# A change to a kernel

A Trainium2 kernel in raw Bass. Each change is traced through the code before it is run; then its result is given, and at the end why.

## The inputs

From the reference program:

~~~python
kernel_name = 'mk_conv_seq_d2_conv_nchw64_r2_2a6a9c'
~~~

The reference program's inputs, by name, type and shape:

~~~text
x: float32 [8, 32, 128, 128]
L0_conv_conv_w: float32 [72, 32]
L0_conv_bn_gamma: float32 [72]
L0_conv_bn_beta: float32 [72]
L0_conv_bn_mean: float32 [72]
L0_conv_bn_var: float32 [72]
L0_conv_lamb_l: float32 [32]
L0_conv_lamb_h: float32 [32]
L0_conv_inside_all: float32 [32, 1, 1]
L1_conv_w1: float32 [32, 32, 20, 20]
~~~

## The kernel

This version passes the check below. Parts that the changes do not touch are left out, as marked.

~~~python
from contextlib import ExitStack
import numpy as np
import concourse.bass as bass
from concourse import mybir
N, C, H = 8, 32, 128
MODES = 20
GROUPS, TAPS = 8, 9
J, Q, S = 4, 3, 2
SQ = S * Q
IDX = SQ + 2
FN = 32
YC = 2 * FN
KT = TAPS + 1
KROWS = GROUPS * TAPS + 2
KPAD = 80
PLANE = SQ * MODES
NB1 = MODES + 1
WIDE = SQ * NB1
ND, NA, NB = 2 * WIDE, 3 * SQ * 8, 4 * WIDE
NTAB = ND + NA + NB
NTERM = 9
HALF = 33
NW = 2 * HALF
NF = MODES + 1
TRIPLES = 12
BPAD = 32
REACH = 4
LOWER = 12
O_LT = 0
O_RU = 2 * YC
O_BAS = O_RU + 4 * FN
O_BT = O_BAS + 3 * WIDE
O_TW = O_BT + N * N
O_LH = O_TW + NW
O_TURN = O_LH + 3 * H
NC128 = O_TURN + S * Q * C
P_A, P_B = 0, C
P_ONE = 2 * C
P_GAMMA, P_BETA, P_MEAN, P_VAR = (P_ONE + 1 + i for i in range(4))
NPAR = P_VAR + 1
def frequency(s, j, q):
    a = min(Q * j + q, MODES // 2)
    return a if s == 0 else (MODES - a) % MODES
def column(s, b):
    return b if s == 0 else (MODES - b) % MODES
def gaussian():
    k = np.exp(-0.5 * np.arange(-REACH, REACH + 1, dtype=np.float32) ** 2)
    return (k / k.sum()).astype(np.float64)
def channel_order():
    return np.arange(C).reshape(2, C // 4, 2).transpose(0, 2, 1).reshape(-1)
def blur_matrix(n):
    k = gaussian()
    m = np.zeros((n, n))
    for o in range(n):
        for i in range(2 * REACH + 1):
            m[o, min(max(o + i - REACH, 0), n - 1)] += k[i]
    return m
def constants():
    th = 2 * np.pi / H
# ... lines 60 to 64 left out
    basis = np.zeros((3, S, Q, NB1))
# ... lines 66 to 115 left out
    taps = np.concatenate([d.reshape(KT, J, ND), f.reshape(KT, J, NA), e.reshape(KT, J, NB)], 2)
    kept = np.concatenate([np.arange(HALF), np.arange(H - HALF, H)])
    tw = np.zeros((2, 2, BPAD, H))
    for b in range(MODES):
        tw[0, 0, b], tw[0, 1, b] = np.cos(th * h * b), -np.sin(th * h * (b + 1))
        tw[1, 0, b], tw[1, 1, b] = -np.sin(th * h * b), -np.cos(th * h * (b + 1))
    rows = blur_matrix(H)
    tw = (tw.reshape(128, H) @ rows.T)[:, kept] * (0.5 / (H * H))
    tw[:, HALF] = 0
    lh = np.zeros((3, 128, H))
    for s in range(3):
        for a in range(MODES + 1):
            lh[s, s * NF + a] = rows @ np.cos(th * h * a)
            lh[s, 64 + s * NF + a] = rows @ np.sin(th * h * a)
    wide = np.zeros((128, NC128), np.float32)
    order = np.arange(C).reshape(C // 2, 2).T.reshape(-1)
    lt = lt.reshape(H // 2, 2, YC).reshape(H // 2, -1)
    wide[:, O_LT:O_RU] = np.concatenate([lt, lt])
    wide[:, O_RU:O_BAS] = ru.reshape(H, -1)
    wide[:, O_BAS:O_BT] = basis.reshape(1, -1)
    wide[:, O_BT:O_TW] = blur_matrix(N).T.reshape(1, -1)
    wide[:, O_TW:O_LH] = tw
    wide[:, O_LH:O_TURN] = lh.reshape(3, 128, H // 2, 2).transpose(1, 0, 3, 2).reshape(128, -1)
    for s in range(S):
        for q in range(Q):
            at = O_TURN + (s * Q + (q if s == 0 else Q - 1 - q)) * C
            wide[q * C:(q + 1) * C, at:at + C] = blur_matrix(C).T[:, order]
    table = np.zeros((KPAD, J * NTAB), np.float32)
    table[:KROWS] = taps.reshape(KT, -1)[[*range(TAPS)] * GROUPS + [TAPS, TAPS // 2]]
    return wide, table
def hartley_conv_kernel(nc, x, wide, taps_table, params, conv_wt, mix_w, out):
    fp32 = mybir.dt.float32
    ALU = mybir.AluOpType
    ACT = mybir.ActivationFunctionType
    AX = mybir.AxisListType
    UNITS = 2
    HC = C // 2
    G1 = 8
    NG1 = C // G1
    def view(ap, *dims):
        return bass.AP(tensor=ap.tensor, offset=ap.offset, ap=[ap.ap[0], *[list(d) for d in dims]])
    def from_(n, least):
        return not isinstance(n, int) or n >= least
    ctx = ExitStack()
    with ctx:
        def sb(name, shape):
            return ctx.enter_context(nc.sbuf_tensor(name, shape, fp32))
        def sem(name):
            return ctx.enter_context(nc.semaphore(name))
        x_ring = sb("x_ring", [128, 2, C // 2, 2, H])
        k_wide = sb("k_wide", [128, NC128])
        table = sb("table", [KPAD, J * NTAB])
        par = sb("par", [KPAD, NPAR])
        conv_sb = sb("conv_sb", [C, GROUPS * TAPS])
        w_sb = sb("w_sb", [128, S * Q * MODES, C])
        y_sb = sb("y_sb", [128, 2, C, 2, FN])
        data = sb("data", [128, 2, IDX, 2, FN])
# ... lines 173 to 182 left out
        idle = sb("idle", [128, 256])
        mixin = sb("mixin", [128, Q * MODES, J, 3, N])
        mixed = sb("mixed", [Q * C, N, S * J, BPAD])
        modes = sb("modes", [128, 2, (C + 2) * NF + 1])
        cols = sb("cols", [128, 2, TRIPLES, NW])
        rows = sb("rows", [128, 2, C // 2, 2, H])
        ps = ctx.enter_context(nc.psum_tensor("ps", [128, 8, 512], fp32))
        consts_in, params_in, table_in, rest_in = map(
            sem, ("consts_in", "params_in", "table_in", "rest_in"))
        weights_in = sem("weights_in")
# ... lines 193 to 199 left out
        zeroed, mixin_dve, mixin_act, mix_done, mixed_act, mixed_dve = map(
            sem, ("zeroed", "mixin_dve", "mixin_act", "mix_done", "mixed_act", "mixed_dve"))
        gaps_zero, turned, modes_act, modes_dve, t_done, cols_act, cols_dve = map(
            sem, ("gaps_zero", "turned", "modes_act", "modes_dve", "t_done", "cols_act", "cols_dve"))
        f_done, rows_act, rows_dve = map(sem, ("f_done", "rows_act", "rows_dve"))
        out_done = [sem(f"out_done{i}") for i in range(2)]
        B_DATA, B_LF, B_COEF = 4, 5, 6
        B_T, B_F = 3, (5, 6, 7)
        B_TURN, B_MIX = 1, 5
        F_LINKS = 7
        WPART = S * Q * MODES // 8
        def const(offset, *dims):
            return view(k_wide[:, offset:offset + 1], *dims)
        block = ctx.enter_context(nc.Block())
        CHUNKS = [(s, r, 6 if s == 0 else 5) for s in range(3) for r in range(2)]
        PLACED = (1, 1, 2, 2, 3, 3)
        ROUND = 3
        @block.sync
        def _(sp):
            row_pairs = x.rearrange("n (k g) h w -> n k (g h w)", g=2).rearrange("n k (q e) -> n q k e", e=2 * H)
            def load(n, g):
                u = n % 2
                if n >= 2:
                    sp.wait_ge(s1_done, (n - 2) * NG1 + g + 1)
                cut = slice(g * G1 // 2, (g + 1) * G1 // 2)
                sp.dma_start(x_ring[:, u, cut, :, :].rearrange("q k r w -> q k (r w)"), row_pairs[n, :, cut, :]
                             ).then_inc(x_in[u * NG1 + g], 16)
            def load_table(j):
                sp.dma_start(table[:, j * NTAB:(j + 1) * NTAB], taps_table[:, j * NTAB:(j + 1) * NTAB]
                             ).then_inc(table_in, 16)
            def load_weights(piece):
                cut = slice(piece * WPART, (piece + 1) * WPART)
                sp.dma_start(w_sb[:, cut, :], mix_w[:, cut, :]).then_inc(weights_in, 16)
            sp.dma_start(k_wide[:, 0:O_BAS], wide[:, 0:O_BAS]).then_inc(consts_in, 16)
            for g in range(NG1):
                load(0, g)
            sp.dma_start(par[:, :], params).then_inc(params_in, 16)
            sp.dma_start(conv_sb[:, :], conv_wt).then_inc(params_in, 16)
            for g in range(NG1):
                load(1, g)
                load_table(g)
            sp.dma_start(k_wide[:, O_BAS:O_TW], wide[:, O_BAS:O_TW]).then_inc(basis_in, 16)
            for n in range(2, N):
                for g in range(NG1):
                    load(n, g)
                    if n in (3, 4):
                        load_weights((n - 3) * NG1 + g)
                if n == 5:
                    sp.dma_start(k_wide[:, O_TW:], wide[:, O_TW:]).then_inc(rest_in, 16)
            by_pair = out.rearrange("n (k g) h w -> n k (g h w)", g=2).rearrange("n k (q e) -> n q k e", e=2 * H)
            def store(n, u):
                for s in range(3):
                    sp.wait_ge(rows_act, n * ROUND + PLACED[2 * s])
                    sp.wait_ge(rows_dve, n * ROUND + PLACED[2 * s])
                    pairs = by_pair[bass.ds(n, 1), :, s:HC:3, :].rearrange("a q k e -> q (a k) e")
                    sp.dma_start(pairs, rows[:, u, s:HC:3, :, :].rearrange("q k r w -> q k (r w)")
                                 ).then_inc(out_done[u], 16)
            for n in range(2):
                store(n, n)
            with sp.Fori(1, N // 2) as it:
                for u in range(2):
                    store(it * 2 + u, u)
            for u in range(2):
                sp.wait_ge(out_done[u], 48 * (N // 2))
        @block.tensor
        def _(pe):
            def keep_busy(count):
                for _ in range(count):
                    nc.tensor.matmul(ps[:, 0, 0:256], idle[:, 0:128], idle[:, :], start=True, stop=True)
            def stage1(n, g):
# ... lines 270 to 274 left out
                for r in range(2):
                    for side in range(2):
                        for odd in range(2):
                            half = slice(odd * 64, odd * 64 + 64)
                            last = nc.tensor.matmul(
# ... lines 280 to 282 left out
                                start=(r == 0), stop=(r == 1))
                last.then_inc(s1_done, 1)
            def stage2(n):
                pe.wait_ge(y_ready, (n + 1) * UNITS)
                if n:
                    pe.wait_ge(data_out, n)
                for part in range(2):
                    for side in range(2):
                        for j in range(J):
                            last = nc.tensor.matmul(
# ... lines 293 to 295 left out
                                start=(side == 0), stop=(side == 1))
                last.then_inc(s2_done, 1)
            def filter_logits(n):
                if n == 0:
                    pe.wait_ge(params_in, 32)
                else:
                    pe.wait_ge(tanh_done, n)
                pe.wait_ge(data_out, n + 1)
                nc.tensor.matmul(ps[0:GROUPS * TAPS, B_LF, 0:1], conv_sb[:, :], data[0:C, n % 2, 0, 0, 0:1],
                                 start=True, stop=True).then_inc(lf_done, 1)
            def coefficients(n):
                if n == 0:
# ... lines 308 to 310 left out
                pe.wait_ge(kb_done, n + 1)
                for bank, lo, size in ((0, 0, ND + NA), (1, ND + NA, NB)):
                    for j in range(J):
                        at = j * NTAB + lo
                        last = nc.tensor.matmul(ps[32 * j:32 * j + 32, B_COEF + bank, 0:size],
                                                kb[0:KROWS, n % 2, :], table[0:KROWS, at:at + size],
                                                start=True, stop=True)
                last.then_inc(coef_done, 1)
            pe.wait_ge(idle_ready, 1)
            keep_busy(3)
# ... lines 321 to 343 left out
            for b in range(MODES):
# ... lines 345 to 351 left out
                if b % 8 == 7 or b == MODES - 1:
                    last.then_inc(mix_done, 1)
            def turn(n):
                if from_(n, 1):
                    pe.wait_ge(modes_act, n)
                    pe.wait_ge(modes_dve, n)
                for s in range(S):
                    for j in range(J):
                        here = [q for q in range(Q) if (Q * j + q <= MODES // 2 if s == 0
                                                        else 0 < Q * j + q < MODES // 2)]
                        a = Q * j + here[0] if s == 0 else MODES - (Q * j + here[-1])
                        first = here[0] if s == 0 else Q - 1 - here[-1]
                        size = len(here) * C
                        for quad in range(4):
                            to = a + quad % 2
                            bank, slot = (0, to) if to < LOWER else (1, to - LOWER)
                            last = nc.tensor.matmul(
                                ps[32 * quad:32 * quad + 32, B_TURN + bank, slot * C:slot * C + size],
                                mixed[:, n, s * J + j, :],
                                k_wide[0:Q * C, O_TURN + (s * Q + first) * C:O_TURN + (s * Q + first) * C + size],
                                start=True, stop=True)
                last.then_inc(turned, 1)
            def await_modes(n):
                pe.wait_ge(modes_act, n + 1)
                pe.wait_ge(modes_dve, n + 1)
                if from_(n, 1):
                    pe.wait_ge(cols_act, n)
                    pe.wait_ge(cols_dve, n)
            def to_columns(n, u):
                for t in range(TRIPLES):
                    first = t // 6 * HC + t % 6 * 3
                    for half in (slice(0, 64), slice(64, 128)):
                        last = nc.tensor.matmul(ps[half, B_T + t // 6, (t % 6) * NW:(t % 6 + 1) * NW],
                                                modes[half, u, first * NF:first * NF + 64],
                                                k_wide[half, O_TW:O_TW + NW], start=True, stop=True)
                    if t in (5, TRIPLES - 1):
                        last.then_inc(t_done, 1)
            def to_rows(n, u, part, next_columns=False):
                if part == 0:
                    pe.wait_ge(cols_act, n + 1)
                    pe.wait_ge(cols_dve, n + 1)
                for k in range(3 * part, 3 * part + 3):
                    s, r, nt = CHUNKS[k]
                    if k >= 3:
                        pe.wait_ge(rows_dve if k % 2 == 0 else rows_act, n * ROUND + PLACED[k - 3])
                    elif from_(n, 1):
                        pe.wait_ge(rows_dve if k % 2 == 0 else rows_act, (n - 1) * ROUND + PLACED[k + 3])
                    if k == 2 and next_columns:
                        await_modes(n + 1)
                    for g in range(2):
                        last = nc.tensor.matmul(ps[64 * g:64 * g + 64, B_F[k % 3], 0:nt * NW],
                                                const(O_LH + s * H + r * H // 2, (1, H // 2)),
                                                cols[:, u, 6 * g:6 * g + nt, :], start=True, stop=True)
                    last.then_inc(f_done, 1)
            keep_busy(2)
            pe.wait_ge(gaps_zero, 1)
            pe.wait_ge(mixed_dve, 1)
            pe.wait_ge(mixed_act, 1)
            turn(0)
            keep_busy(2)
            await_modes(0)
            to_columns(0, 0)
            turn(1)
            for n in range(N):
                to_rows(n, n % 2, 0, next_columns=n + 1 < N)
                if n + 1 < N:
                    to_columns(n + 1, (n + 1) % 2)
                if n + 2 < N:
                    turn(n + 2)
                to_rows(n, n % 2, 1)
        def place_modes(copy, bank, u):
            lo, size = (0, LOWER) if bank == 0 else (LOWER, NF - LOWER)
            return copy(view(modes[:, u, lo:lo + 1], (NF, C), (1, size)),
                        view(ps[:, B_TURN + bank, 0:1], (1, C), (C, size)))
        def place_rows(copy, k, u):
            s, r, nt = CHUNKS[k]
            return copy(view(rows[:, u, s, r, 0:1], (3 * 2 * H, nt), (H - HALF, 2), (1, HALF)),
                        view(ps[:, B_F[k % 3], 0:1], (NW, nt), (HALF, 2), (1, HALF)))
        def unmix(copy, bank):
            b0, nb = bank * 8, min(8, MODES - bank * 8)
            copy(view(mixed[:, 0, 0, b0:b0 + 1], (BPAD, J), (S * J * BPAD, N), (1, nb)),
                 view(ps[0:Q * C, B_MIX + bank, 0:1], (2 * N, J), (1, N), (2 * J * N, nb)))
            skip = 0
            if bank == 0:
                skip = 1
                copy(view(mixed[:, 0, J, 0:1], (BPAD, J), (S * J * BPAD, N)),
                     view(ps[0:Q * C, B_MIX, N:N + 1], (2 * N, J), (1, N)))
            first, at = MODES - b0 - skip, N + skip * 2 * J * N
            return copy(view(mixed[:, 0, J, first:first + 1], (BPAD, J), (S * J * BPAD, N), (-1, nb - skip)),
                        view(ps[0:Q * C, B_MIX + bank, at:at + 1], (2 * N, J), (1, N), (2 * J * N, nb - skip)))
        def place_parts(copy, j):
            part = slice(C * j, C * j + C)
            return copy(view(mixin[part, 0, j, 0, 0:1], (N, 2), (J * 3 * N, Q * MODES), (1, N)),
                        view(acc[part, 0, 0:1], (Q * MODES, 2), (1, Q * MODES), (PLANE, N)))
        def place_minus_odd(j):
            part = slice(C * j, C * j + C)
            return nc.scalar.mul(view(mixin[part, 0, j, 2, 0:1], (J * 3 * N, Q * MODES), (1, N)),
                                 view(acc[part, 0, 0:1], (1, Q * MODES), (PLANE, N)), -1.0)
        @block.scalar
        def _(act):
            def taps(n):
                act.wait_ge(lf_done, n + 1)
                if n == 0:
                    act.wait_ge(gains_done, 2)
                nc.scalar.activation(tap_tanh[0:GROUPS * TAPS, n % 2:n % 2 + 1], ps[0:GROUPS * TAPS, B_LF, 0:1],
                                     ACT.Tanh, bias=bn[0:GROUPS * TAPS, 4:5], scale=bn[0:GROUPS * TAPS, 3:4]
                                     ).then_inc(tanh_done, 1)
                act.wait_ge(tanh_done, n + 1)
                if n >= 2:
                    act.wait_ge(coef_done, n - 1)
                nc.scalar.activation(kb[0:KROWS, n % 2, :], tap_gain[0:KROWS, :], ACT.Copy,
                                     scale=tap_tanh[0:KROWS, n % 2:n % 2 + 1]).then_inc(kb_done, 1)
            act.wait_ge(setup, 2)
            nc.scalar.activation(bn[:, 1:2], bn[:, 0:1], ACT.Sqrt).then_inc(root_done, 1)
            for n in range(N):
                taps(n)
            act.wait_ge(last_share, 1)
            act.wait_ge(zeroed, 2)
            for j in range(J):
                last = place_minus_odd(j)
            last.then_inc(mixin_act, 1)
            act.wait_ge(mix_done, 1)
            unmix(nc.scalar.copy, 0)
            act.wait_ge(mix_done, 3)
            unmix(nc.scalar.copy, 2).then_inc(mixed_act, 1)
            def modes_step(n, u):
                act.wait_ge(turned, n + 1)
                if from_(n, 2):
                    act.wait_ge(t_done, n * 2 - 2)
                place_modes(nc.scalar.copy, 0, u).then_inc(modes_act, 1)
            def cols_step(n, u):
                act.wait_ge(t_done, n * 2 + 1)
                nc.scalar.copy(cols[:, u, 0:6, :], ps[:, B_T, 0:6 * NW]).then_inc(cols_act, 1)
            def rows_step(n, u, it, chunks):
                if from_(it, 1) and chunks[0] < 3:
                    act.wait_ge(out_done[u], it * 48)
                for k in chunks:
                    act.wait_ge(f_done, n * 6 + k + 1)
                    place_rows(nc.scalar.copy, k, u).then_inc(
                        rows_act, 1)
            def write_step(n, u, it):
                rows_step(n, u, it, (0, 2))
                cols_step(n + 1, 1 - u)
                modes_step(n + 2, u)
                rows_step(n, u, it, (4,))
            modes_step(0, 0)
            cols_step(0, 0)
            modes_step(1, 1)
            for n in (0, 1):
                write_step(n, n, 0)
            with act.Fori(1, N // 2 - 1) as it:
                for u in range(2):
                    write_step(it * 2 + u, u, it)
            rows_step(N - 2, 0, N // 2 - 1, (0, 2))
            cols_step(N - 1, 1)
            rows_step(N - 2, 0, N // 2 - 1, (4,))
            rows_step(N - 1, 1, N // 2 - 1, (0, 2, 4))
        @block.vector
        def _(dve):
            tt, tr = nc.vector.tensor_tensor, nc.vector.tensor_reduce
            nc.vector.memset(idle[:, :], 0.5).then_inc(idle_ready, 1)
            def prepare():
                col = lambda at: par[:, at:at + 1]
                nc.vector.memset(tap_tanh[:, :], 1.0).then_inc(setup, 1)
                dve.wait_ge(params_in, 32)
                nc.vector.tensor_scalar(bn[:, 0:1], col(P_VAR), 1e-5, None, ALU.add).then_inc(setup, 1)
                nc.vector.scalar_tensor_tensor(tap_gain[:, :], par[:, P_A:P_A + C], col(P_ONE), par[:, P_B:P_B + C],
                                               op0=ALU.add, op1=ALU.mult).then_inc(gains_done, 1)
                dve.wait_ge(root_done, 1)
                nc.vector.reciprocal(bn[:, 2:3], bn[:, 1:2]).then_inc(setup, 1)
                dve.wait_ge(setup, 3)
                tt(bn[:, 0:1], col(P_GAMMA), bn[:, 2:3], ALU.mult).then_inc(setup, 1)
# ... lines 524 to 528 left out
            def turn_y(n, unit):
                dve.wait_ge(s1_done, n * NG1 + 2 * unit + 2)
                if n >= 2 and unit == 0:
                    dve.wait_ge(s2_done, n - 1)
                half = C // 2
                nc.vector.transpose(
                    view(y_sb[:, n % 2, unit * half, 0, 0:1], (1, half * YC)),
                    view(ps[:, 2 * unit, 0:1], (1, half * YC))).then_inc(y_ready, 1)
            def turn_data(n):
                dve.wait_ge(s2_done, n + 1)
                if n >= 2:
                    dve.wait_ge(lf_done, n - 1)
                nc.vector.transpose(
                    view(data[:, n % 2, 0, 0, 0:1], (FN, 2), (2 * FN, IDX), (1, FN)),
                    view(ps[:, B_DATA, 0:1], (C * IDX, 2), (1, IDX), (IDX, C))).then_inc(data_out, 1)
            def combine_products(m):
                entry = lambda i, part, f, *dims: view(data[:, m % 2, i, part, f:f + 1], *dims)
# ... lines 546 to 550 left out
                tt(view(prod_a[:, 0, 4:5], (8, 3 * SQ), (2, 2), (1, 2)),
                   entry(SQ, 0, NB1, (0, 3 * SQ), (2 * FN, 2), (1, 2)),
                   low(ND + 4, (8, 3 * SQ), (2, 2), (1, 2)), ALU.mult).then_inc(f_step, 1)
                if m:
                    dve.wait_ge(parts_done, m)
# ... lines 556 to 558 left out
                tt(view(terms[:, 2, 0:1], (WIDE, 4), (NB1, SQ), (1, NB1)),
                   entry(SQ, 0, 0, (FN, 4), (0, SQ), (1, NB1)),
                   view(ps[:, B_COEF + 1, 0:1], (WIDE, 4), (NB1, SQ), (1, NB1)), ALU.mult).then_inc(coef_used, 1)
            def combine_edges(m):
                base = m * F_LINKS
                dve.wait_ge(f_step, base + 1)
                tr(coef_a[:, :], prod_a[:, :, :], AX.X, ALU.add).then_inc(f_step, 1)
                dve.wait_ge(f_step, base + 2)
                tt(view(terms[:, 6, 0:1], (NB1, 3 * SQ), (1, NB1)), view(coef_a[:, 0:1], (1, 3 * SQ), (0, NB1)),
                   const(O_BAS, (NB1, 3 * SQ), (1, NB1)), ALU.mult).then_inc(f_step, 1)
            def combine_sum(m):
                base = m * F_LINKS
# ... lines 571 to 585 left out
                for part, op in ((0, ALU.subtract), (1, ALU.add)):
                    last = tt(view(parts[:, m % 2, part, 0:1], (MODES, Q), (1, MODES)), low, high, op)
                last.then_inc(parts_done, 1)
            turn_y(0, 0)
            turn_y(0, 1)
# ... lines 591 to 613 left out
            for k in np.flatnonzero(share):
                last = nc.vector.scalar_tensor_tensor(
                    acc[:, int(k), :], view(parts[:, 1, 0, 0:1], (1, PLANE)), float(share[k]), acc[:, int(k), :],
                    op0=ALU.mult, op1=ALU.add)
            last.then_inc(last_share, 1)
            dve.wait_ge(last_share, 1)
            dve.wait_ge(zeroed, 2)
            for j in range(J):
                last = place_parts(nc.vector.tensor_copy, j)
            last.then_inc(mixin_dve, 1)
            for quad in range(4):
                bank, slot = (1, NF - 1 - LOWER) if quad % 2 == 0 else (0, 0)
                last = nc.vector.memset(ps[32 * quad:32 * quad + 32, B_TURN + bank, slot * C:slot * C + C], 0.0)
            last.then_inc(gaps_zero, 1)
            dve.wait_ge(mix_done, 2)
            unmix(nc.vector.tensor_copy, 1).then_inc(mixed_dve, 1)
            def modes_step(n, u):
                dve.wait_ge(turned, n + 1)
                if from_(n, 2):
                    dve.wait_ge(t_done, n * 2 - 2)
                place_modes(nc.vector.tensor_copy, 1, u).then_inc(modes_dve, 1)
            def cols_step(n, u):
                dve.wait_ge(t_done, n * 2 + 2)
                nc.vector.tensor_copy(cols[:, u, 6:TRIPLES, :],
                                      ps[:, B_T + 1, 0:(TRIPLES - 6) * NW]).then_inc(cols_dve, 1)
            def rows_step(n, u, it, chunks):
                if from_(it, 1) and chunks[0] < 3:
                    dve.wait_ge(out_done[u], it * 48)
                for k in chunks:
                    dve.wait_ge(f_done, n * 6 + k + 1)
                    place_rows(nc.vector.tensor_copy, k, u).then_inc(
                        rows_dve, 1)
            def write_step(n, u, it):
                rows_step(n, u, it, (1,))
                cols_step(n + 1, 1 - u)
                modes_step(n + 2, u)
                rows_step(n, u, it, (3, 5))
            modes_step(0, 0)
            cols_step(0, 0)
            modes_step(1, 1)
            for n in (0, 1):
                write_step(n, n, 0)
            with dve.Fori(1, N // 2 - 1) as it:
                for u in range(2):
                    write_step(it * 2 + u, u, it)
            rows_step(N - 2, 0, N // 2 - 1, (1,))
            cols_step(N - 1, 1)
            rows_step(N - 2, 0, N // 2 - 1, (3, 5))
            rows_step(N - 1, 1, N // 2 - 1, (1, 3, 5))
        @block.gpsimd
        def _(pool):
            tt = nc.gpsimd.tensor_tensor
            nc.gpsimd.memset(mixin[:, :, :, :, :], 0.0)
            nc.gpsimd.memset(mixed[:, :, :, :], 0.0).then_inc(zeroed, 1)
            nc.gpsimd.memset(modes[:, :, :], 0.0)
            nc.gpsimd.memset(rows[:, :, :, :, :], 0.0).then_inc(zeroed, 1)
            pool.wait_ge(basis_in, 16)
            def spread_step(n, u):
                pool.wait_ge(parts_done, n + 1)
                lo = max(n - REACH, 0) if isinstance(n, int) else 0
                src = view(parts[:, u, 0, 0:1], (0, N - lo), (1, PLANE))
                weight = view(k_wide[:, bass.ds(n * N + (O_BT + lo), 1)], (1, N - lo), (0, PLANE))
                if not from_(n, 1):
                    tt(acc[:, :, :], src, weight, ALU.mult).then_inc(acc_done, 1)
                    return
                pool.wait_ge(acc_done, n)
                tt(spread[:, lo:, :], src, weight, ALU.mult).then_inc(spread_done, 1)
                pool.wait_ge(spread_done, n)
                tt(acc[:, lo:, :], acc[:, lo:, :], spread[:, lo:, :], ALU.add).then_inc(acc_done, 1)
            spread_step(0, 0)
            with pool.Fori(0, N // 2 - 2) as it:
                for m, u in ((it * 2 + 1, 1), (it * 2 + 2, 0)):
                    spread_step(m, u)
            spread_step(N - 3, 1)
            spread_step(N - 2, 0)
def kernel(**inputs):
    import concourse.bacc as bacc
    from concourse.bass_utils import run_bass_kernel_spmd
    wide, table = constants()
# ... lines 693 to 703 left out
        at, own = slice(g * TAPS, (g + 1) * TAPS), slice(g * C // GROUPS, (g + 1) * C // GROUPS)
# ... lines 705 to 713 left out
    for at, k in ((P_GAMMA, "bn_gamma"), (P_BETA, "bn_beta"), (P_MEAN, "bn_mean"), (P_VAR, "bn_var")):
# ... lines 715 to 724 left out
    args = [nc.dram_tensor(k, a.shape, mybir.dt.from_np(a.dtype), kind="ExternalInput").ap()
            for k, a in arrays.items()]
    out = nc.dram_tensor("out", (N, C, H, H), mybir.dt.float32, kind="ExternalOutput").ap()
# ... lines 728 to 731 left out
~~~

## The check

Each version is built for the chip and then run in the instruction-level simulator with its race detector on. The run must end, and the outputs must be finite and agree with the reference within bounds. A version can fail by a data race, a semaphore race, a deadlock, NaN or inf, wrong values, a read of memory that it has not written, or a refusal by the build. The simulator fills memory that was never written with NaN and refuses most reads of bytes that still belong to an earlier tile.

## Change 1, to the kernel above

~~~diff
--- before.py
+++ after.py
@@ -19,21 +19,22 @@
 ND, NA, NB = 2 * WIDE, 3 * SQ * 8, 4 * WIDE
 NTAB = ND + NA + NB
 NTERM = 9
+NROW = 912
 HALF = 33
 NW = 2 * HALF
 NF = MODES + 1
-TRIPLES = 12
+SLOTS = C // 2
 BPAD = 32
 REACH = 4
 LOWER = 12
 O_LT = 0
 O_RU = 2 * YC
 O_BAS = O_RU + 4 * FN
-O_BT = O_BAS + 3 * WIDE
+O_BT = O_BAS + 384
 O_TW = O_BT + N * N
 O_LH = O_TW + NW
-O_TURN = O_LH + 3 * H
-NC128 = O_TURN + S * Q * C
+O_TURN = O_LH + H
+NC128 = O_TURN + S * Q * C + 14
 P_A, P_B = 0, C
 P_ONE = 2 * C
 P_GAMMA, P_BETA, P_MEAN, P_VAR = (P_ONE + 1 + i for i in range(4))
@@ -122,27 +123,26 @@
     rows = blur_matrix(H)
     tw = (tw.reshape(128, H) @ rows.T)[:, kept] * (0.5 / (H * H))
     tw[:, HALF] = 0
-    lh = np.zeros((3, 128, H))
-    for s in range(3):
-        for a in range(MODES + 1):
-            lh[s, s * NF + a] = rows @ np.cos(th * h * a)
-            lh[s, 64 + s * NF + a] = rows @ np.sin(th * h * a)
+    lh = np.zeros((2, 2, FN, H))
+    for a in range(NF):
+        lh[:, 0, a] = rows @ np.cos(th * h * a)
+        lh[:, 1, a] = rows @ np.sin(th * h * a)
     wide = np.zeros((128, NC128), np.float32)
     order = np.arange(C).reshape(C // 2, 2).T.reshape(-1)
     lt = lt.reshape(H // 2, 2, YC).reshape(H // 2, -1)
     wide[:, O_LT:O_RU] = np.concatenate([lt, lt])
     wide[:, O_RU:O_BAS] = ru.reshape(H, -1)
-    wide[:, O_BAS:O_BT] = basis.reshape(1, -1)
+    wide[:, O_BAS:O_BAS + 3 * WIDE] = basis.reshape(1, -1)
     wide[:, O_BT:O_TW] = blur_matrix(N).T.reshape(1, -1)
     wide[:, O_TW:O_LH] = tw
-    wide[:, O_LH:O_TURN] = lh.reshape(3, 128, H // 2, 2).transpose(1, 0, 3, 2).reshape(128, -1)
+    wide[:, O_LH:O_TURN] = lh.reshape(128, H // 2, 2).transpose(0, 2, 1).reshape(128, -1)
     for s in range(S):
         for q in range(Q):
             at = O_TURN + (s * Q + (q if s == 0 else Q - 1 - q)) * C
             wide[q * C:(q + 1) * C, at:at + C] = blur_matrix(C).T[:, order]
-    table = np.zeros((KPAD, J * NTAB), np.float32)
-    table[:KROWS] = taps.reshape(KT, -1)[[*range(TAPS)] * GROUPS + [TAPS, TAPS // 2]]
-    return wide, table
+    table = np.zeros((KPAD, J, NROW), np.float32)
+    table[:KROWS, :, :NTAB] = taps[[*range(TAPS)] * GROUPS + [TAPS, TAPS // 2]]
+    return wide, table.reshape(KPAD, -1)
 def hartley_conv_kernel(nc, x, wide, taps_table, params, conv_wt, mix_w, out):
     fp32 = mybir.dt.float32
     ALU = mybir.AluOpType
@@ -164,7 +164,7 @@
             return ctx.enter_context(nc.semaphore(name))
         x_ring = sb("x_ring", [128, 2, C // 2, 2, H])
         k_wide = sb("k_wide", [128, NC128])
-        table = sb("table", [KPAD, J * NTAB])
+        table = sb("table", [KPAD, J * NROW])
         par = sb("par", [KPAD, NPAR])
         conv_sb = sb("conv_sb", [C, GROUPS * TAPS])
         w_sb = sb("w_sb", [128, S * Q * MODES, C])
@@ -184,7 +184,7 @@
         mixin = sb("mixin", [128, Q * MODES, J, 3, N])
         mixed = sb("mixed", [Q * C, N, S * J, BPAD])
         modes = sb("modes", [128, 2, (C + 2) * NF + 1])
-        cols = sb("cols", [128, 2, TRIPLES, NW])
+        cols = sb("cols", [128, 2, SLOTS, NW])
         rows = sb("rows", [128, 2, C // 2, 2, H])
         ps = ctx.enter_context(nc.psum_tensor("ps", [128, 8, 512], fp32))
         consts_in, params_in, table_in, rest_in = map(
@@ -201,19 +201,25 @@
             sem, ("zeroed", "mixin_dve", "mixin_act", "mix_done", "mixed_act", "mixed_dve"))
         gaps_zero, turned, modes_act, modes_dve, t_done, cols_act, cols_dve = map(
             sem, ("gaps_zero", "turned", "modes_act", "modes_dve", "t_done", "cols_act", "cols_dve"))
-        f_done, rows_act, rows_dve = map(sem, ("f_done", "rows_act", "rows_dve"))
-        out_done = [sem(f"out_done{i}") for i in range(2)]
+        f_act, f_dve, rows_act, rows_dve = map(sem, ("f_act", "f_dve", "rows_act", "rows_dve"))
+        out_done = [sem(f"out_done{i}") for i in range(4)]
         B_DATA, B_LF, B_COEF = 4, 5, 6
-        B_T, B_F = 3, (5, 6, 7)
+        B_F = ((5, 6), (7, 0))
         B_TURN, B_MIX = 1, 5
         F_LINKS = 7
         WPART = S * Q * MODES // 8
         def const(offset, *dims):
             return view(k_wide[:, offset:offset + 1], *dims)
         block = ctx.enter_context(nc.Block())
-        CHUNKS = [(s, r, 6 if s == 0 else 5) for s in range(3) for r in range(2)]
-        PLACED = (1, 1, 2, 2, 3, 3)
-        ROUND = 3
+        SHARES = ((0, 7, 3, 0), (7, 13, 4, 0), (13, 16, 2, (NF - LOWER) * C))
+        ROUND = 4
+        def column_bank(slot):
+            for lo, hi, bank, at in SHARES:
+                if slot < hi:
+                    return bank, at + (slot - lo) * NW
+        def keep_columns(copy, share, u):
+            lo, hi, bank, at = SHARES[share]
+            return copy(cols[:, u, lo:hi, :], ps[:, bank, at:at + (hi - lo) * NW])
         @block.sync
         def _(sp):
             row_pairs = x.rearrange("n (k g) h w -> n k (g h w)", g=2).rearrange("n k (q e) -> n q k e", e=2 * H)
@@ -225,7 +231,7 @@
                 sp.dma_start(x_ring[:, u, cut, :, :].rearrange("q k r w -> q k (r w)"), row_pairs[n, :, cut, :]
                              ).then_inc(x_in[u * NG1 + g], 16)
             def load_table(j):
-                sp.dma_start(table[:, j * NTAB:(j + 1) * NTAB], taps_table[:, j * NTAB:(j + 1) * NTAB]
+                sp.dma_start(table[:, j * NROW:(j + 1) * NROW], taps_table[:, j * NROW:(j + 1) * NROW]
                              ).then_inc(table_in, 16)
             def load_weights(piece):
                 cut = slice(piece * WPART, (piece + 1) * WPART)
@@ -247,20 +253,15 @@
                 if n == 5:
                     sp.dma_start(k_wide[:, O_TW:], wide[:, O_TW:]).then_inc(rest_in, 16)
             by_pair = out.rearrange("n (k g) h w -> n k (g h w)", g=2).rearrange("n k (q e) -> n q k e", e=2 * H)
-            def store(n, u):
-                for s in range(3):
-                    sp.wait_ge(rows_act, n * ROUND + PLACED[2 * s])
-                    sp.wait_ge(rows_dve, n * ROUND + PLACED[2 * s])
-                    pairs = by_pair[bass.ds(n, 1), :, s:HC:3, :].rearrange("a q k e -> q (a k) e")
-                    sp.dma_start(pairs, rows[:, u, s:HC:3, :, :].rearrange("q k r w -> q k (r w)")
-                                 ).then_inc(out_done[u], 16)
-            for n in range(2):
-                store(n, n)
-            with sp.Fori(1, N // 2) as it:
-                for u in range(2):
-                    store(it * 2 + u, u)
-            for u in range(2):
-                sp.wait_ge(out_done[u], 48 * (N // 2))
+            for n in range(N):
+                for m in range(2):
+                    sp.wait_ge(rows_act, n * ROUND + 2 * m + 2)
+                    sp.wait_ge(rows_dve, n * ROUND + 2 * m + 2)
+                    part = slice(m * HC // 2, (m + 1) * HC // 2)
+                    sp.dma_start(by_pair[n, :, part, :], rows[:, n % 2, part, :, :].rearrange("q k r w -> q k (r w)")
+                                 ).then_inc(out_done[n % 2 * 2 + m], 16)
+            for half in out_done:
+                sp.wait_ge(half, 16 * (N // 2))
         @block.tensor
         def _(pe):
             def keep_busy(count):
@@ -311,7 +312,7 @@
                 pe.wait_ge(kb_done, n + 1)
                 for bank, lo, size in ((0, 0, ND + NA), (1, ND + NA, NB)):
                     for j in range(J):
-                        at = j * NTAB + lo
+                        at = j * NROW + lo
                         last = nc.tensor.matmul(ps[32 * j:32 * j + 32, B_COEF + bank, 0:size],
                                                 kb[0:KROWS, n % 2, :], table[0:KROWS, at:at + size],
                                                 start=True, stop=True)
@@ -371,62 +372,69 @@
                                 k_wide[0:Q * C, O_TURN + (s * Q + first) * C:O_TURN + (s * Q + first) * C + size],
                                 start=True, stop=True)
                 last.then_inc(turned, 1)
-            def await_modes(n):
+            def to_columns(n):
+                u = n % 2
                 pe.wait_ge(modes_act, n + 1)
                 pe.wait_ge(modes_dve, n + 1)
-                if from_(n, 1):
-                    pe.wait_ge(cols_act, n)
-                    pe.wait_ge(cols_dve, n)
-            def to_columns(n, u):
-                for t in range(TRIPLES):
-                    first = t // 6 * HC + t % 6 * 3
-                    for half in (slice(0, 64), slice(64, 128)):
-                        last = nc.tensor.matmul(ps[half, B_T + t // 6, (t % 6) * NW:(t % 6 + 1) * NW],
-                                                modes[half, u, first * NF:first * NF + 64],
-                                                k_wide[half, O_TW:O_TW + NW], start=True, stop=True)
-                    if t in (5, TRIPLES - 1):
+                for slot in range(SLOTS):
+                    if n and slot == 0:
+                        pe.wait_ge(cols_act, n)
+                    if n and slot == 7:
+                        pe.wait_ge(cols_dve, 2 * n)
+                    bank, at = column_bank(slot)
+                    for c2 in range(2):
+                        place = (slot // 4 % 2) * HC + 2 * (slot // 8 * 4 + slot % 4) + c2
+                        for part in range(2):
+                            half = slice(part * 64, part * 64 + 64)
+                            quad = (c2 * 2 + part) * 32
+                            last = nc.tensor.matmul(ps[quad:quad + 32, bank, at:at + NW],
+                                                    modes[half, u, place * NF:place * NF + FN],
+                                                    k_wide[half, O_TW:O_TW + NW], start=True, stop=True)
+                    if slot in (6, 12, 15):
                         last.then_inc(t_done, 1)
-            def to_rows(n, u, part, next_columns=False):
-                if part == 0:
+            def to_rows(n, m):
+                u = n % 2
+                if m == 0:
                     pe.wait_ge(cols_act, n + 1)
-                    pe.wait_ge(cols_dve, n + 1)
-                for k in range(3 * part, 3 * part + 3):
-                    s, r, nt = CHUNKS[k]
-                    if k >= 3:
-                        pe.wait_ge(rows_dve if k % 2 == 0 else rows_act, n * ROUND + PLACED[k - 3])
-                    elif from_(n, 1):
-                        pe.wait_ge(rows_dve if k % 2 == 0 else rows_act, (n - 1) * ROUND + PLACED[k + 3])
-                    if k == 2 and next_columns:
-                        await_modes(n + 1)
+                    pe.wait_ge(cols_dve, 2 * n + 1)
+                else:
+                    pe.wait_ge(cols_dve, 2 * n + 2)
+                for r in range(2):
+                    group = n * ROUND + 2 * m + r
+                    if group >= 2:
+                        pe.wait_ge(rows_act, group - 1)
+                        pe.wait_ge(rows_dve, group - 1)
                     for g in range(2):
-                        last = nc.tensor.matmul(ps[64 * g:64 * g + 64, B_F[k % 3], 0:nt * NW],
-                                                const(O_LH + s * H + r * H // 2, (1, H // 2)),
-                                                cols[:, u, 6 * g:6 * g + nt, :], start=True, stop=True)
-                    last.then_inc(f_done, 1)
+                        first = m * 8 + g * 4
+                        for c2 in range(2):
+                            half = slice(c2 * 64, c2 * 64 + 64)
+                            mm = nc.tensor.matmul(ps[64 * g:64 * g + 64, B_F[r][c2], 0:4 * NW],
+                                                  k_wide[half, O_LH + r * H // 2:O_LH + (r + 1) * H // 2],
+                                                  cols[half, u, first:first + 4, :], start=True, stop=True)
+                            if g == 1:
+                                mm.then_inc(f_act if c2 == 0 else f_dve, 1)
             keep_busy(2)
             pe.wait_ge(gaps_zero, 1)
             pe.wait_ge(mixed_dve, 1)
             pe.wait_ge(mixed_act, 1)
             turn(0)
             keep_busy(2)
-            await_modes(0)
-            to_columns(0, 0)
+            to_columns(0)
             turn(1)
             for n in range(N):
-                to_rows(n, n % 2, 0, next_columns=n + 1 < N)
+                to_rows(n, 0)
                 if n + 1 < N:
-                    to_columns(n + 1, (n + 1) % 2)
+                    to_columns(n + 1)
                 if n + 2 < N:
                     turn(n + 2)
-                to_rows(n, n % 2, 1)
+                to_rows(n, 1)
         def place_modes(copy, bank, u):
             lo, size = (0, LOWER) if bank == 0 else (LOWER, NF - LOWER)
             return copy(view(modes[:, u, lo:lo + 1], (NF, C), (1, size)),
                         view(ps[:, B_TURN + bank, 0:1], (1, C), (C, size)))
-        def place_rows(copy, k, u):
-            s, r, nt = CHUNKS[k]
-            return copy(view(rows[:, u, s, r, 0:1], (3 * 2 * H, nt), (H - HALF, 2), (1, HALF)),
-                        view(ps[:, B_F[k % 3], 0:1], (NW, nt), (HALF, 2), (1, HALF)))
+        def place_rows(copy, n, m, r, c2):
+            return copy(view(rows[:, n % 2, m * HC // 2 + c2, r, 0:1], (2 * 2 * H, 4), (H - HALF, 2), (1, HALF)),
+                        view(ps[:, B_F[r][c2], 0:1], (NW, 4), (HALF, 2), (1, HALF)))
         def unmix(copy, bank):
             b0, nb = bank * 8, min(8, MODES - bank * 8)
             copy(view(mixed[:, 0, 0, b0:b0 + 1], (BPAD, J), (S * J * BPAD, N), (1, nb)),
@@ -474,38 +482,33 @@
             unmix(nc.scalar.copy, 0)
             act.wait_ge(mix_done, 3)
             unmix(nc.scalar.copy, 2).then_inc(mixed_act, 1)
-            def modes_step(n, u):
+            def modes_step(n):
                 act.wait_ge(turned, n + 1)
-                if from_(n, 2):
-                    act.wait_ge(t_done, n * 2 - 2)
-                place_modes(nc.scalar.copy, 0, u).then_inc(modes_act, 1)
-            def cols_step(n, u):
-                act.wait_ge(t_done, n * 2 + 1)
-                nc.scalar.copy(cols[:, u, 0:6, :], ps[:, B_T, 0:6 * NW]).then_inc(cols_act, 1)
-            def rows_step(n, u, it, chunks):
-                if from_(it, 1) and chunks[0] < 3:
-                    act.wait_ge(out_done[u], it * 48)
-                for k in chunks:
-                    act.wait_ge(f_done, n * 6 + k + 1)
-                    place_rows(nc.scalar.copy, k, u).then_inc(
-                        rows_act, 1)
-            def write_step(n, u, it):
-                rows_step(n, u, it, (0, 2))
-                cols_step(n + 1, 1 - u)
-                modes_step(n + 2, u)
-                rows_step(n, u, it, (4,))
-            modes_step(0, 0)
-            cols_step(0, 0)
-            modes_step(1, 1)
-            for n in (0, 1):
-                write_step(n, n, 0)
-            with act.Fori(1, N // 2 - 1) as it:
-                for u in range(2):
-                    write_step(it * 2 + u, u, it)
-            rows_step(N - 2, 0, N // 2 - 1, (0, 2))
-            cols_step(N - 1, 1)
-            rows_step(N - 2, 0, N // 2 - 1, (4,))
-            rows_step(N - 1, 1, N // 2 - 1, (0, 2, 4))
+                if n >= 2:
+                    act.wait_ge(t_done, n * 3 - 3)
+                place_modes(nc.scalar.copy, 0, n % 2).then_inc(modes_act, 1)
+            def cols_step(n):
+                if n >= 2:
+                    act.wait_ge(f_act, (n - 1) * ROUND)
+                    act.wait_ge(f_dve, (n - 1) * ROUND)
+                act.wait_ge(t_done, n * 3 + 1)
+                keep_columns(nc.scalar.copy, 0, n % 2).then_inc(cols_act, 1)
+            def rows_step(n, m):
+                if n >= 2:
+                    act.wait_ge(out_done[n % 2 * 2 + m], n // 2 * 16)
+                for r in range(2):
+                    act.wait_ge(f_act, n * ROUND + 2 * m + r + 1)
+                    place_rows(nc.scalar.copy, n, m, r, 0).then_inc(rows_act, 1)
+            modes_step(0)
+            cols_step(0)
+            modes_step(1)
+            for n in range(N):
+                rows_step(n, 0)
+                if n + 1 < N:
+                    cols_step(n + 1)
+                if n + 2 < N:
+                    modes_step(n + 2)
+                rows_step(n, 1)
         @block.vector
         def _(dve):
             tt, tr = nc.vector.tensor_tensor, nc.vector.tensor_reduce
@@ -627,39 +630,35 @@
             last.then_inc(gaps_zero, 1)
             dve.wait_ge(mix_done, 2)
             unmix(nc.vector.tensor_copy, 1).then_inc(mixed_dve, 1)
-            def modes_step(n, u):
+            def modes_step(n):
                 dve.wait_ge(turned, n + 1)
-                if from_(n, 2):
-                    dve.wait_ge(t_done, n * 2 - 2)
-                place_modes(nc.vector.tensor_copy, 1, u).then_inc(modes_dve, 1)
-            def cols_step(n, u):
-                dve.wait_ge(t_done, n * 2 + 2)
-                nc.vector.tensor_copy(cols[:, u, 6:TRIPLES, :],
-                                      ps[:, B_T + 1, 0:(TRIPLES - 6) * NW]).then_inc(cols_dve, 1)
-            def rows_step(n, u, it, chunks):
-                if from_(it, 1) and chunks[0] < 3:
-                    dve.wait_ge(out_done[u], it * 48)
-                for k in chunks:
-                    dve.wait_ge(f_done, n * 6 + k + 1)
-                    place_rows(nc.vector.tensor_copy, k, u).then_inc(
-                        rows_dve, 1)
-            def write_step(n, u, it):
-                rows_step(n, u, it, (1,))
-                cols_step(n + 1, 1 - u)
-                modes_step(n + 2, u)
-                rows_step(n, u, it, (3, 5))
-            modes_step(0, 0)
-            cols_step(0, 0)
-            modes_step(1, 1)
-            for n in (0, 1):
-                write_step(n, n, 0)
-            with dve.Fori(1, N // 2 - 1) as it:
-                for u in range(2):
-                    write_step(it * 2 + u, u, it)
-            rows_step(N - 2, 0, N // 2 - 1, (1,))
-            cols_step(N - 1, 1)
-            rows_step(N - 2, 0, N // 2 - 1, (3, 5))
-            rows_step(N - 1, 1, N // 2 - 1, (1, 3, 5))
+                if n >= 2:
+                    dve.wait_ge(t_done, n * 3 - 3)
+                place_modes(nc.vector.tensor_copy, 1, n % 2).then_inc(modes_dve, 1)
+            def cols_step(n):
+                if n >= 2:
+                    dve.wait_ge(f_act, (n - 1) * ROUND)
+                    dve.wait_ge(f_dve, (n - 1) * ROUND)
+                dve.wait_ge(t_done, n * 3 + 2)
+                keep_columns(nc.vector.tensor_copy, 1, n % 2).then_inc(cols_dve, 1)
+                dve.wait_ge(t_done, n * 3 + 3)
+                keep_columns(nc.vector.tensor_copy, 2, n % 2).then_inc(cols_dve, 1)
+            def rows_step(n, m):
+                if n >= 2:
+                    dve.wait_ge(out_done[n % 2 * 2 + m], n // 2 * 16)
+                for r in range(2):
+                    dve.wait_ge(f_dve, n * ROUND + 2 * m + r + 1)
+                    place_rows(nc.vector.tensor_copy, n, m, r, 1).then_inc(rows_dve, 1)
+            modes_step(0)
+            cols_step(0)
+            modes_step(1)
+            for n in range(N):
+                rows_step(n, 0)
+                if n + 1 < N:
+                    cols_step(n + 1)
+                if n + 2 < N:
+                    modes_step(n + 2)
+                rows_step(n, 1)
         @block.gpsimd
         def _(pool):
             tt = nc.gpsimd.tensor_tensor
~~~

### Trace

1. The diff, in order.
- Constants: `NROW = 912`, `SLOTS = 16`, `O_BAS` region padded to 384, `O_LH` region cut to H, tail of 14.
- `constants()`: `lh` becomes (2, 2, FN, H); the table is padded to `NROW` per j.
- Buffers: `table` grows, `cols` becomes [128, 2, 16, 66].
- Semaphores: `f_done` splits into `f_act` and `f_dve`; `out_done` becomes four.
- PSUM: `B_T` goes; `B_F = ((5, 6), (7, 0))`; `SHARES` puts column results in banks 3, 4 and part of 2.
- Sync: the stores go by halves m, and the loop is unrolled.
- PE: the table stride, `to_columns` and `to_rows` are rewritten; `turn` is untouched.
- ACT and DVE: `modes_step`, `cols_step` and `rows_step` are rewritten, and the loops are unrolled.

2. Offsets. WIDE = 6*21 = 126, so the basis takes 378 of 384 and the rest is zero. NTAB = 252+144+504 = 900, which fits in 912. The load, the allocation and the coefficient reads all use `j * NROW`. Space: `k_wide` changes by 6-256+14 = -236 words, `table` by +36, `cols` by +528, so about 1.3 KiB more per partition. The full total cannot be formed from the printed lines, but the growth is small.

3. Is the channel mapping right? `place = (slot // 4 % 2) * HC + 2 * (slot // 8 * 4 + slot % 4) + c2`. Slot 0, c2=0 gives place 0; slot 5, c2=1 gives 16+2+1 = 19; slot 15, c2=1 gives 31. The turned order is evens, then odds, so place 19 is channel 7, which is pair 3, g=1. `to_rows` with m=0, g=1 takes slots 4 to 7, so slot 5 is j=1. `place_rows` puts it at pair 0+1+2*1 = 3, partitions 64 to 127. These agree, for the end slots also.

4. Do the 32-wide reads of `modes` meet bad bytes? Place 31 reads 651 to 682 of 715. Data ends at 672, and the rest is zeroed by `memset(modes)`, which comes before `zeroed` reaches 2. Rows a >= 21 meet zero rows of `lh`. Quadrant `c2*2+part` matches the cos/sin order of `lh[c2, part]`. Values are sound.

5. Operand legality. `to_columns` contracts 64 partitions starting at 0 or 64 and writes 32 partitions at 0, 32, 64 or 96. Different row halves write different quadrants. `to_rows` uses row half c2 with its own bank per c2, 264 columns. Bank extents: 7*66 = 462, 6*66 = 396, 288+3*66 = 486; all are at most 512.

6. Row groups. Group = 4n+2m+r. Before reusing the banks of group-2, PE waits for `group - 1` from both readers. At group 2 that is 1; at the last, group 31, it is 30: one placement per earlier group. ACT waits for `f_act`, incremented on g=1 of c2=0, after g=0 of the same bank; PE matmuls complete in program order. DVE does likewise with `f_dve`. Bank 0 is new here; its earlier users were stage 1, its DVE reader `turn_y`, and `keep_busy`, which precede the mixing waits or run on PE itself. This closes.

7. `cols` reuse. At n=2, `cols_step` waits for `f_act >= 4` and `f_dve >= 4`, the whole of image 0. `to_rows(n, 0)` needs slots 0 to 7: `cols_act >= n+1` and `cols_dve >= 2n+1`. The second half needs `2n+2`. `modes_step(2)` waits for `t_done >= 3`, all of columns 0; at n=7 it waits for 18, columns 0 to 5. All close.

8. Stores. Image n, half m waits for `n*4+2m+2` on both placers. At n=2 the placers wait for 16 on `out_done[m]`; at n=6, 48. Each semaphore has one transfer in flight, and the final wait is 64. The order rows, columns, modes, rows on ACT and DVE matches PE's rows, columns, turn, rows, so no cycle appears.

9. Bank 2 now has two tenants. `turn` writes `ps[32 * quad:..., B_TURN + bank, ...]`, bank 2 columns 0 to 287 for `to >= 12`. Slots 13 to 15 sit at 288 to 485 of the same bank, in all quadrants. Can PE write the turned part while DVE reads the column part? PE issues `to_columns(0)` then `turn(1)`. `turn(1)` waits only for `modes_act >= 1` and `modes_dve >= 1`, already met by `to_columns(0)`. DVE does `modes_step(0)`, then `cols_step(0)`, whose last copy reads bank 2 once `t_done >= 3`. That increment comes from the matmul just before `turn(1)`. `turn(1)` has no wait on `cols_dve`.

10. Does any later line order them? For n+2 = 4, `turn(4)` waits for `modes_dve >= 4`, made by `modes_step(3)`, which DVE runs before `cols_step(3)`. The read of share 2 for image 3 gives `cols_dve` 8, first demanded by `to_rows(3, 1)` or by slot 7 of `to_columns(4)`, both after `turn(4)`. So every round leaves the pair unordered. In `turn`, s=0 writes bank 1 first (a = 0, 3, 6, 9), and s=1, j=0 has a = 18, bank 2. That delay may separate them in time but does not order them.

11. Bytes are disjoint, 0 to 287 against 288 to 485. The Trainium skill's PSUM page says a TensorE write and a VectorE read on one bank and quadrant collide even at disjoint columns, and that guarding must be by bank and quadrant. The removed layout kept banks 3 and 4 apart from banks 1 and 2, so this exposure is new.

12. The opposite direction closes: `to_columns(n)` writes bank 2 only after `modes_dve >= n+1`, so `place_modes` has finished there.

13. Weighing: values, counts, space growth and progress hold. The one fault found is bank 2, PE writing in `turn` against DVE's `keep_columns` of share 2, unordered from image 0 onward. Its disjoint columns and the likely time gap leave some room for a pass; the forecast is a PSUM bank conflict.

Verdict before the run: it fails with a data race (chance of passing: 33 in 100).

### Result

The version failed with a data race.

~~~text
PsumBankConflict: PSUM bank conflict (core 0): PE WRITE(ps) and the earlier DVE READ(ps) both use PSUM bank 2, partitions 0-31, and nothing orders them: the earlier instruction is DVE instruction #147 and engine PE is only synchronized with DVE instructions through #145.
Prior Instruction I-2382 : DVE TensorCopy wait:S[t_done]>=3 out=[dt.float32@cols_set+858:[[2112, 128], [1, 198]]] in=[dt.float32@ps_set+1312:[[4096, 128], [1, 198]]]  update:S[cols_dve]++1
Current Instruction I-1001 :  PE Matmult out=[dt.float32@ps_set+1216:[[4096, 32], [1, 64]]] in=[dt.float32@k_wide_set+994:[[1104, 96], [1, 64]], dt.float32@mixed_set+384:[[2048, 96], [1, 32]]] start_tensor_calc=True stop_tensor_calc=True tile_size=(128, 32) tile_position=(0, 0) 
~~~

## Trying a fix

Step 9 found this fault. DVE #147 is `keep_columns` of share 2 for image 0 (ps 1312, bank 2 column 288); the PE write at 1216 is `turn(1)`, column 192. `turn` needs its own wait on `cols_dve`, 2 per image.

~~~diff
--- before.py
+++ after.py
@@ -357,4 +357,5 @@
                     pe.wait_ge(modes_act, n)
                     pe.wait_ge(modes_dve, n)
+                    pe.wait_ge(cols_dve, 2 * n)
                 for s in range(S):
                     for j in range(J):
~~~

`cols_dve` reaches 2n when DVE has read share 2 of image n-1, the last column read before `turn(n)`. PE has issued those columns already, and DVE runs `cols_step(n - 1)` before `modes_step(n)`, so no cycle forms, from `turn(1)` to `turn(7)`. Banks 0 and 5 to 7 keep their group waits. No buffer grows. The remaining risk is a second fault hidden behind the first, in the rewritten row stage or its values. Chance of passing: 88 in 100.

The patched version passed the check.

The run confirms that one wait on `cols_dve` in `turn` orders the bank 2 accesses, and the check found no second fault behind the first; the patched version was not run on a chip. The patch cures the fault. It stands at the head of `turn`, so the bank 1 matmuls wait too, though only those on bank 2 need it; that possible overlap is given up. The new layout stays whole, and the printed code shows no other place to mend.

## Why change 1 failed

The deciding rule, from the simulator and the Trainium skill's PSUM page, goes by bank and quadrant: two engines' accesses there must be ordered even at disjoint columns. Before the change the columns lay in banks 3 and 4, apart from the banks 1 and 2 that `turn` fills, so `turn` needed no wait on their readers.

On a chip, an overlap would raise `PSUM_COLLISION` and likely spoil the read; whether the two overlap in time is not run.

The trace in hindsight. The forecast was right, for the right cause. Step 9 decided it by finding no `cols_dve` wait in `turn(1)`, and step 11 supplied the bank rule. One number needs correcting: step 2's "`table` by +36" should be +48, since J is 4 and each row grows by 12 per j. The sum becomes 340 words, 1360 bytes, so its "about 1.3 KiB" survives. The result settles step 13's doubt: neither disjoint columns nor the "likely time gap" let the version through. Step 6's mention of stage 1 in bank 0 rests partly on left-out lines. The trace named no second fault, and the patched version showed none.

To carry over. When results move into the spare columns of a PSUM bank that another stage fills, check that any two accesses there by different engines, reads and writes alike, are ordered in both directions, by bank and quadrant and not by column.
